# A change to a kernel

A Trainium2 kernel in raw Bass. Each change is traced through the code before it is run; then its result is given, and at the end why.

## The inputs

From the reference program:

~~~python
kernel_name = 'mk_flamingo_gated_d1_seqx_r4_3ddd8d'
~~~

The reference program's inputs, by name, type and shape:

~~~text
x: float32 [4, 512, 512]
ctx_2048: float32 [4, 1601, 512]
g_xattn: float32 [1]
g_ffn: float32 [1]
L0_ffn_w_gate: float32 [1408, 512]
L0_ffn_w_up: float32 [1408, 512]
L0_ffn_w_down: float32 [512, 1408]
L0_ffn_up_reorder_index: int32 [512]
L0_ffn_down_reorder_index: int32 [1408]
~~~

## The kernel

This version passes the check below.

~~~python
import concourse.bass as bass
from concourse import mybir
from contextlib import ExitStack
def flamingo_gated_block(nc, x_d, ctx_d, gx_d, gf_d, wg_d, wu_d, wd_d, didx_d, out_d):
    nc.disable_value_cache = True
    f32, f16, bf16, i32 = mybir.dt.float32, mybir.dt.float16, mybir.dt.bfloat16, mybir.dt.int32
    ALU = mybir.AluOpType
    ACT = mybir.ActivationFunctionType
    AX = mybir.AxisListType
    B, S, D = x_d.shape
    SK = ctx_d.shape[1]
    I = wg_d.shape[0]
    P = 128
    H = 16
    HD = D // H
    SCALE = HD ** -0.5
    MASKED = -10000.0
    QT = S // P
    NG, GH = 4, 4
    NEAR = SK - S
    NF = 9
    FL = NEAR // NF
    NT = NF + QT
    KT = [(FL * t, FL) for t in range(NF)] + [(NEAR + P * i, P) for i in range(QT)]
    ST = 3 * HD + 1
    IT = I // P
    DC = D // P
    GC = 4
    CW = I // GC
    FP8_MAX = 448.0
    EXP_BITS = 0x7F800000
    MIN_EXP, ROUND = 2.0 ** -6, 1.5 * 2.0 ** 20
    NEG = -1.0e30
    EPS = 1e-5
    VW = 2 * HD + 1
    LAG = 3
    MAX_AT = 14
    UNITS = GH * NT
    CH = 52
    on_dve = [n % 4 == 1 for n in range(NG * UNITS)]
    low_at = [sum(on_dve[m] == on_dve[n] for m in range(n + 1)) for n in range(NG * UNITS)]
    DVE_LOW = sum(on_dve)
    POOL_LOW = NG * UNITS - DVE_LOW
    assert NF * FL == NEAR and IT * P == I
    chunks = []
    for hh in range(GH):
        for qt in range(QT):
            end = NEAR + P * (qt + 1)
            for c in range((end + 511) // 512):
                chunks.append((hh, qt, c, 512 * c, min(512 * c + 512, end)))
    assert len(chunks) == CH
    with ExitStack() as ctx:
        def sb(name, shape, dt=f32):
            return ctx.enter_context(nc.sbuf_tensor(name, shape, dt))
        def sem(name):
            return ctx.enter_context(nc.semaphore(name))
        idf = sb("idf", [P, P])
        idh = sb("idh", [P, P], f16)
        idb = sb("idb", [P, P], bf16)
        onesf = sb("onesf", [P, P])
        later = sb("later", [P, P])
        maskT = sb("maskT", [P, P], bf16)
        floor = sb("floor", [P, GH, QT])
        count = sb("count", [P, QT])
        cneg = sb("cneg", [P, 1])
        half = sb("half", [P, QT])
        gates = sb("gates", [1, 2])
        tg = sb("tg", [P, 2])
        idx = sb("idx", [P, IT], i32)
        wgu = sb("wgu", [P, DC, 2 * I], bf16)
        wdn = sb("wdn", [P, IT, D], bf16)
        wsb = sb("wsb", [P, 2 * I])
        wdb = sb("wdb", [P, D])
        xs = sb("xs", [P, QT, D])
        ctxt = sb("ctxt", [P, NT, D])
        vst = sb("vst", [P, NT, H, VW], f16)
        kTh = sb("kTh", [P, NG, SK], f16)
        kTl = sb("kTl", [P, NG, SK], f16)
        qTh = sb("qTh", [P, NG, S], f16)
        qTl = sb("qTl", [P, NG, S], f16)
        kst = [sb(f"kst{i}", [ST, GH, SK], f16) for i in range(2)]
        qst = [sb(f"qst{i}", [ST, GH, S], f16) for i in range(2)]
        suf = sb("suf", [P, QT, D])
        NP, NL = 6, 4
        pr = sb("pr", [P, NP, S])
        prh = pr[:, :, :].bitcast(bf16).rearrange("p n (s two) -> p n s two", two=2)[:, :, :, 1]
        prl = sb("prl", [P, NL, S], f16)
        oT = sb("oT", [VW, S])
        stat = sb("stat", [P, QT, 6])
        mv = sb("mv", [P, QT, 2])
        ve = sb("ve", [P, QT])
        rstd = sb("rstd", [P, QT])
        mch = sb("mch", [P, GH, QT, 4])
        mg = sb("mg", [P, GH, QT])
        m16 = sb("m16", [P, 2, GH, QT], f16)
        mrow = sb("mrow", [GH, 2, S], f16)
        w = sb("w", [P, 2, GH, QT])
        cmb = sb("cmb", [P, 2, QT, HD])
        den = sb("den", [P, 3, QT])
        qtT = prl[:, 0:3, :].bitcast(bf16).rearrange("p a b -> p (a b)")[:, 0:IT * P].rearrange("p (c n) -> p c n", c=IT)
        qxT = sb("qxT", [P, DC, P], bf16)
        sc = sb("sc", [P, 8])
        flat = ctxt[:, :, :].rearrange("p t d -> p (t d)")
        t_g, t_u, t_v, t_m = (flat[:, i * I:(i + 1) * I] for i in range(4))
        t_q = flat[:, 4 * I:4 * I + I // 2].bitcast(bf16)
        wring = [flat[:, i * D:(i + 1) * D] for i in range(2)]
        wdt = t_u[:, 0:I]
        diag = flat[:, 4 * I + I // 2:4 * I + I // 2 + P]
        ps = ctx.enter_context(nc.psum_tensor("ps", [P, 8, 512], f32))
        def bank16(n, dt):
            return ps[:, n, :].bitcast(dt)
        consts, gin, idx_in = sem("consts"), sem("gin"), sem("idx_in")
        gate_mm, gate_th = sem("gate_mm"), sem("gate_th")
        wrow_in = [sem("wrow_in0"), sem("wrow_in1")]
        wdn_in, wq_ready, wT_mm, wT_sb, wrow_used = (sem(n) for n in ("wdn_in", "wq_ready", "wT_mm", "wT_sb", "wrow_used"))
        dve_s = sem("dve_s")
        x_in, ctx_in = sem("x_in"), sem("ctx_in")
        var_ready, rstd_ready = sem("var_ready"), sem("rstd_ready")
        xl_ready, tp_mm, hi_done, lo_done = sem("xl_ready"), sem("tp_mm"), sem("hi_done"), sem("lo_done")
        vh_done, low_pool, low_dve = sem("vh_done"), sem("low_pool"), sem("low_dve")
        vst_done, suf_mm, suf_done = sem("vst_done"), sem("suf_mm"), sem("suf_done")
        stk = [sem("stk0"), sem("stk1")]
        mx_mm, mx_red, m_ready, mT_mm, mrow_ready = (sem(n) for n in ("mx_mm", "mx_red", "m_ready", "mT_mm", "mrow_ready"))
        mrow_in = [sem("mrow_in0"), sem("mrow_in1")]
        w_done, qk_mm, ex_done, pv_done = sem("w_done"), sem("qk_mm"), sem("ex_done"), sem("pv_done")
        o_ev, o_tr, o_done = sem("o_ev"), sem("o_tr"), sem("o_done")
        qx_ready, qxT_mm, qxT_sb = sem("qx_ready"), sem("qxT_mm"), sem("qxT_sb")
        gu_mm, g_sc, th_done, gu_used = sem("gu_mm"), sem("g_sc"), sem("th_done"), sem("gu_used")
        qt_ready, qtT_mm, qtT_sb, dn_mm = sem("qt_ready"), sem("qtT_mm"), sem("qtT_sb"), sem("dn_mm")
        y_done, out_st = sem("y_done"), sem("out_st")
        NTP = QT + NT
        STK = 6 * GH * 16
        XT = QT * 16
        NJ = 2 * IT + DC
        block = ctx.enter_context(nc.Block())
        def put_shift(sp, b, g):
            sp.wait_ge(mrow_ready, b * NG + g + 1)
            for hh in range(GH):
                sp.dma_start(qst[g % 2][ST - 1:ST, hh, :], mrow[hh:hh + 1, g % 2, :]).then_inc(mrow_in[g % 2], 16)
        def put_stacks(sp, b, g):
            if g >= 2:
                sp.wait_ge(pv_done, b * NG * UNITS + (g - 1) * UNITS)
            for part, (kp, qp) in enumerate(((kTh, qTh), (kTl, qTh), (kTh, qTl))):
                to = slice(HD * part, HD * part + HD)
                for r in range(GH):
                    rows = slice(HD * r, HD * r + HD)
                    sp.dma_start(kst[g % 2][to, r, :], kp[rows, g, :]).then_inc(stk[g % 2], 16)
                    sp.dma_start(qst[g % 2][to, r, :], qp[rows, g, :]).then_inc(stk[g % 2], 16)
        @block.sync
        def _(sp):
            sp.dma_start(idx[:, :], didx_d.rearrange("(p t) -> p t", t=IT)).then_inc(idx_in, 16)
            sp.dma_start(gates[0:1, 0:1], gx_d.rearrange("(a n) -> a n", a=1)).then_inc(gin, 16)
            sp.dma_start(gates[0:1, 1:2], gf_d.rearrange("(a n) -> a n", a=1)).then_inc(gin, 16)
            for o in range(DC):
                sp.wait_ge(wrow_used, 2 * IT + o)
                sp.dma_start(wdt, wd_d[o * P:(o + 1) * P, :]).then_inc(wdn_in, 16)
            sp.wait_ge(wT_sb, NJ)
            with sp.Fori(0, B) as b:
                sp.dma_start(xs[:, :, :], x_d[b].rearrange("(t p) d -> p t d", p=P)).then_inc(x_in, 16)
                sp.dma_start(ctxt[0:FL, 0:NF, :], ctx_d[b, 0:NEAR, :].rearrange("(t p) d -> p t d", p=FL)).then_inc(ctx_in, 16)
                sp.dma_start(ctxt[:, NF:NT, :], ctx_d[b, NEAR:SK, :].rearrange("(t p) d -> p t d", p=P)).then_inc(ctx_in, 16)
                sp.wait_ge(hi_done, b * NTP + NTP)
                sp.wait_ge(lo_done, b * NTP + NTP)
                put_stacks(sp, b, 0)
                put_stacks(sp, b, 1)
                put_shift(sp, b, 0)
                put_shift(sp, b, 1)
                for g in range(2, NG):
                    put_stacks(sp, b, g)
                    put_shift(sp, b, g)
                for qt in range(QT):
                    sp.wait_ge(y_done, b * QT + qt + 1)
                    sp.dma_start(out_d[b, qt * P:(qt + 1) * P, :], xs[:, qt, :]).then_inc(out_st, 16)
                sp.wait_ge(out_st, b * XT + XT)
                sp.nop(nofuse=True)
        @block.gpsimd
        def _(pool):
            nc.gpsimd.memset(idf[:, :], 0.0).then_inc(consts, 1)
            pool.wait_ge(consts, 1)
            nc.gpsimd.memset(onesf[:, :], 1.0).then_inc(consts, 1)
            pool.wait_ge(consts, 2)
            nc.gpsimd.memset(maskT[:, :], 0.0).then_inc(consts, 1)
            pool.wait_ge(consts, 3)
            nc.gpsimd.memset(floor[:, :, :], MASKED / SCALE).then_inc(consts, 1)
            pool.wait_ge(consts, 4)
            nc.gpsimd.memset(cneg[:, :], MASKED).then_inc(consts, 1)
            pool.wait_ge(consts, 5)
            nc.gpsimd.memset(half[:, :], -0.5).then_inc(consts, 1)
            pool.wait_ge(consts, 6)
            nc.gpsimd.memset(vst[:, :, :, 2 * HD:VW], 1.0).then_inc(consts, 1)
            pool.wait_ge(consts, 7)
            nc.gpsimd.memset(kst[0][ST - 1:ST, :, :], 1.0).then_inc(consts, 1)
            pool.wait_ge(consts, 8)
            nc.gpsimd.memset(kst[1][ST - 1:ST, :, :], 1.0).then_inc(consts, 1)
            pool.wait_ge(consts, 9)
            nc.gpsimd.memset(mch[:, :, :, :], -3.0e38).then_inc(consts, 1)
            pool.wait_ge(consts, 10)
            nc.gpsimd.iota(count[:, :], [[-P, QT]], base=S - 1, channel_multiplier=-1,
                           allow_small_or_imprecise_dtypes=True).then_inc(consts, 1)
            pool.wait_ge(consts, 11)
            nc.gpsimd.affine_select(out=idf[:, :], in_=idf[:, :], compare_op=ALU.not_equal, fill=1.0, base=0,
                                    pattern=[[-1, P]], channel_multiplier=1).then_inc(consts, 1)
            pool.wait_ge(consts, 12)
            nc.gpsimd.affine_select(out=maskT[:, :], in_=maskT[:, :], compare_op=ALU.is_ge, fill=NEG, base=0,
                                    pattern=[[1, P]], channel_multiplier=-1).then_inc(consts, 1)
            pool.wait_ge(consts, 13)
            nc.gpsimd.affine_select(out=later[:, :], in_=onesf[:, :], compare_op=ALU.is_gt, fill=0.0, base=0,
                                    pattern=[[-1, P]], channel_multiplier=1).then_inc(consts, 1)
            pool.wait_ge(consts, 14)
            nc.gpsimd.affine_select(out=floor[:, :, :], in_=floor[:, :, :], compare_op=ALU.is_gt, fill=-3.0e38,
                                    base=S - 1, pattern=[[0, GH], [-P, QT]], channel_multiplier=-1).then_inc(consts, 1)
            pool.wait_ge(consts, 15)
            nc.gpsimd.tensor_copy(idh[:, :], idf[:, :]).then_inc(consts, 1)
            pool.wait_ge(consts, 16)
            nc.gpsimd.tensor_copy(idb[:, :], idf[:, :]).then_inc(consts, 1)
            pool.wait_ge(consts, 17)
            pool.wait_ge(idx_in, 16)
            for j in range(2 * IT):
                if j >= 2:
                    pool.wait_ge(wrow_used, j - 1)
                nc.gpsimd.indirect_dma_start(
                    out=wring[j % 2], out_offset=None, in_=(wg_d if j % 2 == 0 else wu_d)[:, :],
                    in_offset=bass.IndirectOffsetOnAxis(ap=idx[:, j // 2:j // 2 + 1], axis=0)).then_inc(wrow_in[j % 2], 16)
            with pool.Fori(0, B) as b:
                pool.wait_ge(var_ready, 2 * b + 1)
                nc.gpsimd.tensor_tensor(rstd[:, :], ve[:, :], half[:, :], ALU.pow).then_inc(rstd_ready, 1)
                for t, (k0, kn) in enumerate(KT):
                    pool.wait_ge(vh_done, b * NT + t + 1)
                    nc.gpsimd.tensor_tensor(vst[0:kn, t, :, HD:2 * HD],
                                            ctxt[0:kn, t, :].rearrange("p (h d) -> p h d", h=H),
                                            vst[0:kn, t, :, 0:HD], ALU.subtract).then_inc(vst_done, 1)
                for n in range(NG * UNITS):
                    if on_dve[n]:
                        continue
                    t = n % NT
                    q0 = max(0, t - NF) * P
                    kn = KT[t][1]
                    if n >= NL:
                        pool.wait_ge(pv_done, b * NG * UNITS + n - NL + 1)
                    pool.wait_ge(ex_done, b * NG * UNITS + n + 1)
                    nc.gpsimd.tensor_tensor(prl[0:kn, n % NL, q0:S], pr[0:kn, n % NP, q0:S], prh[0:kn, n % NP, q0:S],
                                            ALU.subtract).then_inc(low_pool, 1)
                pool.wait_ge(var_ready, 2 * b + 2)
                nc.gpsimd.tensor_tensor(rstd[:, :], ve[:, :], half[:, :], ALU.pow).then_inc(rstd_ready, 1)
        def act_shift(act, b, g):
            act.wait_ge(m_ready, b * NG + g + 1)
            nc.scalar.activation(w[:, g % 2, :, :], m16[:, g % 2, :, :], ACT.Exp, bias=cneg[:, 0:1],
                                 scale=SCALE).then_inc(w_done, 1)
            act.wait_ge(mT_mm, b * NG + g + 1)
            if g >= 2:
                act.wait_ge(mrow_in[g % 2], b * 2 * GH * 16 + (g // 2) * GH * 16)
            nc.scalar.copy(mrow[:, g % 2, :], bank16(7, f16)[0:GH, 0:S]).then_inc(mrow_ready, 1)
        def act_out(act, b, h):
            act.wait_ge(pv_done, b * NG * UNITS + (h + 1) * NT)
            if h >= 1:
                act.wait_ge(o_tr, b * H + h)
            nc.scalar.copy(oT[:, :], ps[0:VW, 2 + h % 2, :]).then_inc(o_ev, 1)
        @block.scalar
        def _(act):
            act.wait_ge(consts, 17)
            act.wait_ge(gate_mm, 1)
            nc.scalar.activation(tg[:, :], ps[:, 3, 0:2], ACT.Tanh).then_inc(gate_th, 1)
            for j in range(NJ):
                act.wait_ge(wT_mm, j + 1)
                if j < 2 * IT:
                    t, c0 = j // 2, (j % 2) * I
                    nc.scalar.copy(wgu[:, :, c0 + t * P:c0 + (t + 1) * P],
                                   bank16(6, bf16)[:, 0:D].rearrange("p (c n) -> p c n", c=DC))
                    nc.scalar.copy(wsb[:, c0 + t * P:c0 + (t + 1) * P], ps[:, 4, 0:P]).then_inc(wT_sb, 1)
                else:
                    o = j - 2 * IT
                    nc.scalar.copy(wdn[:, 0:8, o * P:(o + 1) * P],
                                   bank16(6, bf16).rearrange("p (c n) -> p c n", c=8))
                    nc.scalar.copy(wdn[:, 8:IT, o * P:(o + 1) * P],
                                   bank16(7, bf16)[:, 0:(IT - 8) * P].rearrange("p (c n) -> p c n", n=P))
                    nc.scalar.copy(wdb[:, o * P:(o + 1) * P], ps[:, 4, 0:P]).then_inc(wT_sb, 1)
            with act.Fori(0, B) as b:
                for i in range(NTP):
                    act.wait_ge(tp_mm, b * NTP + i + 1)
                    src = ps[:, 6 + i % 2, :].rearrange("p (g n) -> p g n", g=NG)
                    if i < QT:
                        nc.scalar.copy(qTh[:, :, i * P:(i + 1) * P], src).then_inc(hi_done, 1)
                    else:
                        k0, kn = KT[i - QT]
                        nc.scalar.copy(kTh[:, :, k0:k0 + kn], src[:, :, 0:kn]).then_inc(hi_done, 1)
                for t, (k0, kn) in enumerate(KT):
                    nc.scalar.copy(vst[0:kn, t, :, 0:HD],
                                   ctxt[0:kn, t, :].rearrange("p (h d) -> p h d", h=H)).then_inc(vh_done, 1)
                for qt in range(QT):
                    act.wait_ge(suf_mm, b * QT + qt + 1)
                    nc.scalar.copy(suf[:, qt, :], ps[:, 2 + qt % 2, :]).then_inc(suf_done, 1)
                act_shift(act, b, 0)
                for g in range(NG):
                    for u in range(UNITS):
                        hh, t = divmod(u, NT)
                        q0 = max(0, t - NF) * P
                        kn = KT[t][1]
                        n = g * UNITS + u
                        act.wait_ge(qk_mm, b * NG * UNITS + n + 1)
                        if n >= NP:
                            act.wait_ge(pv_done, b * NG * UNITS + n - NP + 1)
                        nc.scalar.activation(pr[0:kn, n % NP, q0:S], ps[0:kn, n % 2, q0:S], ACT.Exp,
                                             scale=SCALE).then_inc(ex_done, 1)
                        if u == MAX_AT + CH // 2 + 2 and g + 1 < NG:
                            act_shift(act, b, g + 1)
                        if t == LAG and n >= NT:
                            act_out(act, b, g * GH + hh - 1)
                act_out(act, b, H - 1)
                for qt in range(QT):
                    act.wait_ge(qxT_mm, b * QT + qt + 1)
                    nc.scalar.copy(qxT[:, :, :], bank16(6, bf16)[:, 0:D].rearrange("p (c n) -> p c n", c=DC)).then_inc(qxT_sb, 1)
                    for c in range(GC):
                        n = qt * GC + c
                        act.wait_ge(g_sc, b * QT * GC + n + 1)
                        nc.scalar.activation(t_v[:, c * CW:(c + 1) * CW], t_g[:, c * CW:(c + 1) * CW], ACT.Tanh,
                                             scale=0.5).then_inc(th_done, 1)
                    act.wait_ge(qtT_mm, b * QT + qt + 1)
                    nc.scalar.copy(qtT[:, 0:8, :], bank16(6, bf16).rearrange("p (c n) -> p c n", c=8))
                    nc.scalar.copy(qtT[:, 8:IT, :],
                                   bank16(7, bf16)[:, 0:(IT - 8) * P].rearrange("p (c n) -> p c n", n=P)).then_inc(qtT_sb, 1)
        def max_chunk(pe, b, g, j):
            hh, qt, c, k0, k1 = chunks[j]
            n = g * CH + j
            if j == 0:
                pe.wait_ge(stk[g % 2], b * 2 * STK + (g // 2 + 1) * STK)
            if n >= 2:
                pe.wait_ge(mx_red, b * NG * CH + n - 1)
            bank = 4 + n % 2
            d0 = NEAR + P * qt
            lo, hi = max(k0, d0), min(k1, d0 + P)
            last = nc.tensor.matmul(ps[:, bank, 0:k1 - k0], qst[g % 2][0:ST - 1, hh, qt * P:(qt + 1) * P],
                                    kst[g % 2][0:ST - 1, hh, k0:k1], start=True, stop=(hi <= lo))
            if hi > lo:
                last = nc.tensor.matmul(ps[:, bank, lo - k0:hi - k0], maskT[:, :], idb[:, lo - d0:hi - d0],
                                        start=False, stop=True)
            last.then_inc(mx_mm, 1)
        def shift_rows(pe, b, g):
            pe.wait_ge(m_ready, b * NG + g + 1)
            for qt in range(QT):
                last = nc.tensor.transpose(bank16(7, f16)[0:GH, qt * P:(qt + 1) * P], m16[:, g % 2, :, qt], idh[:, :])
            last.then_inc(mT_mm, 1)
        def score_unit(pe, b, g, u):
            hh, t = divmod(u, NT)
            k0, kn = KT[t]
            n = g * UNITS + u
            q0 = max(0, t - NF) * P
            if n >= 2:
                pe.wait_ge(ex_done, b * NG * UNITS + n - 1)
            last = nc.tensor.matmul(ps[0:kn, n % 2, q0:S], kst[g % 2][:, hh, k0:k0 + kn], qst[g % 2][:, hh, q0:S],
                                    start=True, stop=(t < NF))
            if t >= NF:
                last = nc.tensor.matmul(ps[:, n % 2, q0:q0 + P], idb[:, :], maskT[:, :], start=False, stop=True)
            last.then_inc(qk_mm, 1)
        def value_unit(pe, b, g, u):
            hh, t = divmod(u, NT)
            kn = KT[t][1]
            n = g * UNITS + u
            h = g * GH + hh
            q0 = max(0, t - NF) * P
            if t == 0 and h >= 2:
                pe.wait_ge(o_ev, b * H + h - 1)
            if on_dve[n]:
                pe.wait_ge(low_dve, b * DVE_LOW + low_at[n])
            else:
                pe.wait_ge(low_pool, b * POOL_LOW + low_at[n])
            for part, exps in enumerate((prh[0:kn, n % NP, q0:S], prl[0:kn, n % NL, q0:S])):
                last = nc.tensor.matmul(ps[0:VW, 2 + h % 2, q0:S], vst[0:kn, t, h, :], exps,
                                        start=(t == 0 and part == 0), stop=(t == NT - 1 and part == 1))
            last.then_inc(pv_done, 1)
        def turn_out(pe, b, h):
            pe.wait_ge(o_ev, b * H + h + 1)
            if h >= 1:
                pe.wait_ge(o_done, b * H + h)
            pe.nop(nofuse=True)
            for qt in range(QT):
                last = nc.tensor.transpose(ps[:, 6, qt * VW:(qt + 1) * VW],
                                           oT[:, qt * P:(qt + 1) * P], idf[0:VW, 0:VW])
            last.then_inc(o_tr, 1)
        def ffn_tile(pe, b, qt):
            pe.wait_ge(qx_ready, b * QT + qt + 1)
            for c in range(DC):
                last = nc.tensor.transpose(bank16(6, bf16)[:, c * P:(c + 1) * P], t_q[:, c * P:(c + 1) * P], idb[:, :])
            last.then_inc(qxT_mm, 1)
            pe.wait_ge(qxT_sb, b * QT + qt + 1)
            for c in range(GC):
                n = qt * GC + c
                if n >= 2:
                    pe.wait_ge(gu_used, b * QT * GC + n - 1)
                for side in range(2):
                    for k in range(DC):
                        last = nc.tensor.matmul(ps[:, 2 * (n % 2) + side, 0:CW], qxT[:, k, :],
                                                wgu[:, k, side * I + c * CW:side * I + (c + 1) * CW],
                                                start=(k == 0), stop=(k == DC - 1))
                last.then_inc(gu_mm, 1)
            pe.wait_ge(qt_ready, b * QT + qt + 1)
            for c in range(IT):
                last = nc.tensor.transpose(bank16(6 + c // 8, bf16)[:, (c % 8) * P:(c % 8 + 1) * P],
                                           t_q[:, c * P:(c + 1) * P], idb[:, :])
            last.then_inc(qtT_mm, 1)
            pe.wait_ge(qtT_sb, b * QT + qt + 1)
            if qt >= 1:
                pe.wait_ge(y_done, b * QT + qt)
            for c in range(IT):
                last = nc.tensor.matmul(ps[:, 4, :], qtT[:, c, :], wdn[:, c, :], start=(c == 0), stop=(c == IT - 1))
            last.then_inc(dn_mm, 1)
        @block.tensor
        def _(pe):
            pe.wait_ge(consts, 17)
            pe.wait_ge(gin, 32)
            nc.tensor.matmul(ps[:, 3, 0:2], onesf[0:1, :], gates[0:1, :], start=True, stop=True).then_inc(gate_mm, 1)
            for j in range(NJ):
                pe.wait_ge(wq_ready, j + 1)
                if j >= 1:
                    pe.wait_ge(wT_sb, j)
                quant = (t_q[:, 0:D].rearrange("p (c n) -> p c n", c=DC) if j < 2 * IT
                         else t_q.rearrange("p (n c) -> p c n", c=IT))
                for c in range(DC if j < 2 * IT else IT):
                    nc.tensor.transpose(bank16(6 + c // 8, bf16)[:, (c % 8) * P:(c % 8 + 1) * P],
                                        quant[:, c, :], idb[:, :])
                nc.tensor.matmul(ps[:, 4, 0:P], onesf[:, :], diag, start=True, stop=True).then_inc(wT_mm, 1)
            with pe.Fori(0, B) as b:
                for i in range(NTP):
                    if i < QT:
                        pe.wait_ge(xl_ready, b * QT + i + 1)
                        src, kn = pr[:, i % 2, :], P
                    else:
                        if i == QT:
                            pe.wait_ge(ctx_in, b * 32 + 32)
                        kn = KT[i - QT][1]
                        src = ctxt[0:kn, i - QT, :]
                    if i >= 2:
                        pe.wait_ge(lo_done, b * NTP + i - 1)
                    for g in range(NG):
                        last = nc.tensor.transpose(ps[:, 6 + i % 2, g * P:g * P + kn], src[:, g * P:(g + 1) * P],
                                                   idf[0:kn, 0:kn])
                    last.then_inc(tp_mm, 1)
                for qt in range(QT):
                    if qt >= 2:
                        pe.wait_ge(suf_done, b * QT + qt - 1)
                    for i in range(qt, QT):
                        last = nc.tensor.matmul(ps[:, 2 + qt % 2, :], (later if i == qt else onesf)[:, :],
                                                ctxt[:, NF + i, :], start=(i == qt), stop=(i == QT - 1))
                    last.then_inc(suf_mm, 1)
                pe.wait_ge(suf_done, b * QT + QT)
                pe.wait_ge(vst_done, b * NT + NT)
                for j in range(CH):
                    max_chunk(pe, b, 0, j)
                shift_rows(pe, b, 0)
                for g in range(NG):
                    pe.wait_ge(mrow_in[g % 2], b * 2 * GH * 16 + (g // 2 + 1) * GH * 16)
                    for u in range(UNITS + LAG):
                        if u < UNITS:
                            score_unit(pe, b, g, u)
                            if g + 1 < NG and 0 <= u - MAX_AT < CH // 2:
                                max_chunk(pe, b, g + 1, 2 * (u - MAX_AT))
                                max_chunk(pe, b, g + 1, 2 * (u - MAX_AT) + 1)
                            if g + 1 < NG and u == MAX_AT + CH // 2 + 2:
                                shift_rows(pe, b, g + 1)
                        if u >= LAG:
                            value_unit(pe, b, g, u - LAG)
                        if u < UNITS and u % NT == LAG + 3 and g * GH + u // NT >= 1:
                            turn_out(pe, b, g * GH + u // NT - 1)
                turn_out(pe, b, H - 1)
                for qt in range(QT):
                    ffn_tile(pe, b, qt)
        class Steps:
            def __init__(self, dve, base):
                self.dve, self.base, self.n = dve, base, 0
            def step(self, ins):
                ins.then_inc(dve_s, 1)
                self.n += 1
                return ins
            def settle(self):
                self.dve.wait_ge(dve_s, self.base + self.n)
        def round_fp8(s, out, v, m):
            s.settle()
            s.step(nc.vector.tensor_scalar(m.bitcast(i32), v.bitcast(i32), EXP_BITS, None, ALU.bitwise_and))
            s.settle()
            s.step(nc.vector.tensor_scalar(m, m, MIN_EXP, ROUND, ALU.max, ALU.mult))
            s.settle()
            s.step(nc.vector.tensor_tensor(v, v, m, ALU.add))
            s.settle()
            return nc.vector.tensor_tensor(out, v, m, ALU.subtract)
        BATCH_STEPS = 2 * 2 * QT + 2 * NG + 8 * H + 20 * QT
        def norm_stats(dve, s, b, which):
            for qt in range(QT):
                s.step(nc.vector.bn_stats(stat[:, qt, :], xs[:, qt, :]))
            s.settle()
            dve.nop(nofuse=True)
            for qt in range(QT):
                s.step(nc.vector.bn_aggr(mv[:, qt, :], stat[:, qt, :]))
            s.settle()
            nc.vector.tensor_scalar(ve[:, :], mv[:, :, 1], EPS, None, ALU.add).then_inc(var_ready, 1)
            dve.wait_ge(rstd_ready, 2 * b + which + 1)
        def max_reduce(dve, s, b, g, j):
            hh, qt, c, k0, k1 = chunks[j]
            n = g * CH + j
            dve.wait_ge(mx_mm, b * NG * CH + n + 1)
            nc.vector.tensor_reduce(mch[:, hh, qt, c:c + 1], ps[:, 4 + n % 2, 0:k1 - k0], AX.X, ALU.max).then_inc(mx_red, 1)
        def low_part(dve, b, n):
            t = n % NT
            q0, kn = max(0, t - NF) * P, KT[t][1]
            if n >= NL:
                dve.wait_ge(pv_done, b * NG * UNITS + n - NL + 1)
            dve.wait_ge(ex_done, b * NG * UNITS + n + 1)
            nc.vector.tensor_tensor(prl[0:kn, n % NL, q0:S], pr[0:kn, n % NP, q0:S], prh[0:kn, n % NP, q0:S],
                                    ALU.subtract).then_inc(low_dve, 1)
        def max_finish(dve, s, b, g):
            dve.wait_ge(mx_red, b * NG * CH + (g + 1) * CH)
            if g >= 1:
                dve.wait_ge(m_ready, b * NG + g)
            s.step(nc.vector.tensor_reduce(mg[:, :, :], mch[:, :, :, :], AX.X, ALU.max))
            s.settle()
            s.step(nc.vector.tensor_tensor(mg[:, :, :], mg[:, :, :], floor[:, :, :], ALU.max))
            s.settle()
            nc.vector.tensor_scalar(m16[:, g % 2, :, :], mg[:, :, :], -1.0, None, ALU.mult).then_inc(m_ready, 1)
        def join_out(dve, s, b, h):
            g, hh = divmod(h, GH)
            cols = slice(h * HD, (h + 1) * HD)
            ww = w[:, g % 2, hh, :]
            got = ps[:, 6, 0:QT * VW].rearrange("p (t d) -> p t d", t=QT)
            wide = [P, QT, HD]
            dve.wait_ge(w_done, b * NG + g + 1)
            s.settle()
            s.step(nc.vector.tensor_tensor(den[:, 0, :], ww, count[:, :], ALU.mult))
            s.step(nc.vector.tensor_tensor(cmb[:, 0, :, :], suf[:, :, cols], ww.unsqueeze(2).broadcast_to(wide), ALU.mult))
            dve.wait_ge(o_tr, b * H + h + 1)
            s.settle()
            s.step(nc.vector.tensor_tensor(den[:, 1, :], den[:, 0, :], got[:, :, 2 * HD], ALU.add))
            s.step(nc.vector.tensor_tensor(cmb[:, 1, :, :], cmb[:, 0, :, :], got[:, :, 0:HD], ALU.add))
            s.settle()
            nc.vector.tensor_tensor(cmb[:, 1, :, :], cmb[:, 1, :, :], got[:, :, HD:2 * HD], ALU.add).then_inc(o_done, 1)
            s.settle()
            s.step(nc.vector.reciprocal(den[:, 2, :], den[:, 1, :]))
            s.settle()
            s.step(nc.vector.tensor_scalar(den[:, 0, :], den[:, 2, :], tg[:, 0:1], None, ALU.mult))
            s.settle()
            dve.wait_ge(o_done, b * H + h + 1)
            s.step(nc.vector.tensor_tensor(cmb[:, 0, :, :], cmb[:, 1, :, :],
                                           den[:, 0, :].unsqueeze(2).broadcast_to(wide), ALU.mult))
            s.settle()
            s.step(nc.vector.tensor_tensor(xs[:, :, cols], xs[:, :, cols], cmb[:, 0, :, :], ALU.add))
        def ffn_rows(dve, s, b, qt):
            xc, v = pr[:, 0, :], pr[:, 1, :]
            if qt >= 1:
                dve.wait_ge(y_done, b * QT + qt)
            s.step(nc.vector.tensor_scalar(xc, xs[:, qt, :], mv[:, qt, 0:1], rstd[:, qt:qt + 1], ALU.subtract, ALU.mult))
            s.settle()
            s.step(nc.vector.tensor_reduce(sc[:, 0:1], xc, AX.X, ALU.max, apply_absolute_value=True))
            s.settle()
            s.step(nc.vector.tensor_scalar(sc[:, 1:2], sc[:, 0:1], 1.0 / FP8_MAX, None, ALU.mult))
            s.settle()
            s.step(nc.vector.reciprocal(sc[:, 2:3], sc[:, 1:2]))
            s.step(nc.vector.tensor_scalar(sc[:, 3:4], sc[:, 1:2], 0.5, None, ALU.mult))
            s.settle()
            s.step(nc.vector.tensor_scalar(v, xc, sc[:, 2:3], None, ALU.mult))
            round_fp8(s, t_q[:, 0:D], v, t_m[:, 0:D]).then_inc(qx_ready, 1)
            for c in range(GC):
                n = qt * GC + c
                cols = slice(c * CW, (c + 1) * CW)
                dve.wait_ge(gu_mm, b * QT * GC + n + 1)
                nc.vector.scalar_tensor_tensor(t_g[:, cols], ps[:, 2 * (n % 2), 0:CW], sc[:, 1:2], wsb[:, cols],
                                               ALU.mult, ALU.mult).then_inc(g_sc, 1)
                nc.vector.scalar_tensor_tensor(t_u[:, cols], ps[:, 2 * (n % 2) + 1, 0:CW], sc[:, 3:4],
                                               wsb[:, I + c * CW:I + (c + 1) * CW], ALU.mult, ALU.mult).then_inc(gu_used, 1)
            dve.wait_ge(th_done, b * QT * GC + (qt + 1) * GC)
            dve.wait_ge(g_sc, b * QT * GC + (qt + 1) * GC)
            s.step(nc.vector.scalar_tensor_tensor(t_v, t_v, 1.0, t_g, ALU.add, ALU.mult))
            dve.wait_ge(gu_used, b * QT * GC + (qt + 1) * GC)
            s.settle()
            s.step(nc.vector.tensor_tensor(t_v, t_v, t_u, ALU.mult))
            s.settle()
            s.step(nc.vector.tensor_reduce(sc[:, 4:5], t_v, AX.X, ALU.max, apply_absolute_value=True))
            s.settle()
            s.step(nc.vector.tensor_scalar(sc[:, 5:6], sc[:, 4:5], 1.0 / FP8_MAX, None, ALU.mult))
            s.settle()
            s.step(nc.vector.reciprocal(sc[:, 6:7], sc[:, 5:6]))
            s.step(nc.vector.tensor_scalar(sc[:, 7:8], sc[:, 5:6], tg[:, 1:2], None, ALU.mult))
            s.settle()
            s.step(nc.vector.tensor_scalar(t_v, t_v, sc[:, 6:7], None, ALU.mult))
            round_fp8(s, t_q, t_v, t_m).then_inc(qt_ready, 1)
            dve.wait_ge(dn_mm, b * QT + qt + 1)
            s.step(nc.vector.scalar_tensor_tensor(t_m[:, 0:D], ps[:, 4, :], sc[:, 7:8], wdb[:, :], ALU.mult, ALU.mult))
            s.settle()
            nc.vector.tensor_tensor(xs[:, qt, :], xs[:, qt, :], t_m[:, 0:D], ALU.add).then_inc(y_done, 1)
        @block.vector
        def _(dve):
            dve.wait_ge(consts, 17)
            s = Steps(dve, 0)
            for j in range(NJ):
                if j < 2 * IT:
                    dve.wait_ge(wrow_in[j % 2], 16 * (j // 2 + 1))
                    rows, n = wring[j % 2], D
                else:
                    dve.wait_ge(wdn_in, 16 * (j - 2 * IT + 1))
                    rows, n = wdt, I
                if j >= 1:
                    dve.wait_ge(wT_mm, j)
                v, m = t_v[:, 0:n], t_m[:, 0:n]
                s.step(nc.vector.tensor_reduce(sc[:, 0:1], rows, AX.X, ALU.max, apply_absolute_value=True))
                s.settle()
                s.step(nc.vector.tensor_scalar(sc[:, 1:2], sc[:, 0:1], 1.0 / FP8_MAX, None, ALU.mult))
                s.settle()
                s.step(nc.vector.reciprocal(sc[:, 2:3], sc[:, 1:2]))
                s.settle()
                s.step(nc.vector.tensor_scalar(diag, idf[:, :], sc[:, 1:2], None, ALU.mult))
                nc.vector.tensor_scalar(v, rows, sc[:, 2:3], None, ALU.mult).then_inc(wrow_used, 1)
                dve.wait_ge(wrow_used, j + 1)
                round_fp8(s, t_q[:, 0:n], v, m).then_inc(wq_ready, 1)
            setup = s.n
            with dve.Fori(0, B) as b:
                s = Steps(dve, b * BATCH_STEPS + setup)
                dve.wait_ge(x_in, b * 16 + 16)
                norm_stats(dve, s, b, 0)
                for qt in range(QT):
                    if qt >= 2:
                        dve.wait_ge(tp_mm, b * NTP + qt - 1)
                    nc.vector.tensor_scalar(pr[:, qt % 2, :], xs[:, qt, :], mv[:, qt, 0:1], rstd[:, qt:qt + 1],
                                            ALU.subtract, ALU.mult).then_inc(xl_ready, 1)
                for i in range(NTP):
                    dve.wait_ge(hi_done, b * NTP + i + 1)
                    src = ps[:, 6 + i % 2, :].rearrange("p (g n) -> p g n", g=NG)
                    if i < QT:
                        hi, lo, kn = qTh[:, :, i * P:(i + 1) * P], qTl[:, :, i * P:(i + 1) * P], P
                    else:
                        k0, kn = KT[i - QT]
                        hi, lo = kTh[:, :, k0:k0 + kn], kTl[:, :, k0:k0 + kn]
                    nc.vector.tensor_tensor(lo, src[:, :, 0:kn], hi, ALU.subtract).then_inc(lo_done, 1)
                for j in range(CH):
                    max_reduce(dve, s, b, 0, j)
                max_finish(dve, s, b, 0)
                dve.wait_ge(suf_done, b * QT + QT)
                dve.wait_ge(gate_th, 1)
                for g in range(NG):
                    for u in range(UNITS):
                        if g + 1 < NG and 0 <= u - MAX_AT < CH // 2:
                            max_reduce(dve, s, b, g + 1, 2 * (u - MAX_AT))
                            max_reduce(dve, s, b, g + 1, 2 * (u - MAX_AT) + 1)
                        if g + 1 < NG and u == MAX_AT + CH // 2:
                            max_finish(dve, s, b, g + 1)
                        if u >= 1 and on_dve[g * UNITS + u - 1]:
                            low_part(dve, b, g * UNITS + u - 1)
                        if u % NT == LAG + 4 and g * GH + u // NT >= 1:
                            join_out(dve, s, b, g * GH + u // NT - 1)
                join_out(dve, s, b, H - 1)
                s.settle()
                norm_stats(dve, s, b, 1)
                for qt in range(QT):
                    ffn_rows(dve, s, b, qt)
                assert s.n == BATCH_STEPS, s.n
_INS = ['x', 'ctx_2048', 'g_xattn', 'g_ffn', 'L0_ffn_w_gate', 'L0_ffn_w_up', 'L0_ffn_w_down', 'L0_ffn_down_reorder_index']
def kernel(**inputs):
    import numpy as np
    import concourse.bacc as bacc
    from concourse import mybir as mb
    from concourse.bass_utils import run_bass_kernel_spmd as run
    nc = bacc.Bacc("TRN2", target_bir_lowering=False, num_devices=1)
    arrays, args = {}, []
    for name in _INS:
        a = np.ascontiguousarray(inputs[name])
        arrays[f"in_{name}"] = a
        args.append(nc.dram_tensor(f"in_{name}", a.shape, mb.dt.from_np(a.dtype), kind="ExternalInput").ap())
    out = nc.dram_tensor("out_0", inputs['x'].shape, mb.dt.float32, kind="ExternalOutput").ap()
    flamingo_gated_block(nc, *args, out)
    r = run(nc, [arrays], core_ids=[0])
    return r.results[0]["out_0"]
~~~

## The check

Each version is built for the chip and then run in the instruction-level simulator with its race detector on. The run must end, and the outputs must be finite and agree with the reference within bounds. A version can fail by a data race, a semaphore race, a deadlock, NaN or inf, wrong values, a read of memory that it has not written, or a refusal by the build. The simulator fills memory that was never written with NaN and refuses most reads of bytes that still belong to an earlier tile.

## Change 1, to the kernel above

~~~diff
--- before.py
+++ after.py
@@ -37,7 +37,8 @@
     MAX_AT = 14
     UNITS = GH * NT
     CH = 52
-    on_dve = [n % 4 == 1 for n in range(NG * UNITS)]
+    on_dve = [n % 2 == 1 and (n // UNITS == NG - 1 or not MAX_AT <= n % UNITS < MAX_AT + CH // 2)
+              for n in range(NG * UNITS)]
     low_at = [sum(on_dve[m] == on_dve[n] for m in range(n + 1)) for n in range(NG * UNITS)]
     DVE_LOW = sum(on_dve)
     POOL_LOW = NG * UNITS - DVE_LOW
~~~

### Trace

1. The diff has one hunk, redefining the list `on_dve`. Before, it selected `n % 4 == 1`. Now it selects odd `n` when the group is the last one, or when `n % UNITS` lies outside `[MAX_AT, MAX_AT + CH // 2)`. Through it move `low_at`, `DVE_LOW`, `POOL_LOW`, the split of writes into `prl`, and the counts of `low_dve` and `low_pool`. No buffer, bank or shape changes.

2. Sizes. Scores fill `ps[..., q0:S]` in a 512-wide bank, so S is at most 512 and QT at most 4. `assert len(chunks) == CH` needs 13 chunks per head, while `mch` has 4 places per query tile. QT = 3 gives at most 12, so QT = 4, NT = 13 and UNITS = 52. There are 208 units per batch.

3. New split. 52 is even, so the parity of n equals the parity of u. For g = 0..2 the chosen u are 1,3,...,13 (7 of them) and 41,43,...,51 (6), together 13. For g = 3 all 26 odd u are chosen. DVE_LOW = 3*13 + 26 = 65 and POOL_LOW = 143. The old split gave 52 and 156.

4. Can two engines write one `prl` slot without order? Slot is `n % NL`. Both writers wait `pv_done >= ... n - NL + 1` and `ex_done >= ... n + 1`. For n = 5 on the vector engine that is pv_done 2, so unit 1, the slot's former user, is consumed. The wait does not depend on which engine wrote before, so the slot is protected. The operands are those the vector engine used already, in SBUF, in the same shapes.

5. Do the vector engine's other duties in the window cross with the new work? At u = 14 it runs `max_reduce` for chunks 0 and 1, then `low_part` for 13, which needs ex_done 14 and pv_done 10. TensorE has issued value unit 9 at its u = 12 and score 13 at u = 13, before the chunk matmuls of u = 14. Value unit 13 comes at u = 16. Chunks 2 and 3 at u = 15 need only the reductions of u = 14. No cycle forms there. At u = 46, `low_part` for 45 precedes `join_out`; the turn for that join is issued at TensorE's u = 45 and value unit 45 only at u = 48, so this also closes.

6. Does every selected unit get its `low_part`? The vector loop is `for u in range(UNITS)` with `if u >= 1 and on_dve[g * UNITS + u - 1]` and `low_part(dve, b, g * UNITS + u - 1)`. First trip u = 0 emits nothing. u = 2 emits unit 1. A middle trip, u = 42, emits 41. The last trip, u = 51, tests unit 50, which is even. Unit 51 is tested by no trip: the next group's u = 0 fails `u >= 1`, and its u = 1 tests unit 52.

7. Was unit 51 selected earlier? 51 % 4 = 3, and 103, 155 and 207 also leave 3, so the old list never chose the last unit of a group. The new list chooses 51: it is odd and outside 14..39.

8. Does GpSimd produce it instead? Its loop has `if on_dve[n]: continue`, so it skips 51. Nobody writes `prl` slot 51 % 4 = 3 for that unit.

9. What does TensorE do? In group 0 of batch 0, `value_unit` for u = 51 runs `pe.wait_ge(low_dve, b * DVE_LOW + low_at[n])` with low_at[51] = 13. The vector engine has made 7 + 5 = 12 increments (1..13, then 41..49).

10. Could the next group's first increment satisfy the wait, leaving stale data rather than a stop? The thirteenth increment belongs to unit 53, issued at g = 1, u = 2. It waits `ex_done >= 54`. ScalarE makes the 54th exponential only after `qk_mm >= 54`. TensorE issues score 53 inside the g = 1 loop, while value unit 51 is issued at u = 54 of the g = 0 loop `range(UNITS + LAG)`, before it. TensorE waits for the vector engine, the vector engine for ScalarE, and ScalarE for TensorE.

11. Can anyone else break it? `low_dve` is incremented only in `low_part`. GpSimd at n = 52 waits ex_done 53, which also needs a score from group 1. Sync is behind `pv_done` 52 for the stacks of group 2. No engine can advance.

12. Weighing: the stop is reached on every schedule, in group 0 of the first batch, before any output is written. The unwritten slot of step 8 is never read because the wait holds TensorE. Slot reuse and the window order close. The forecast is a deadlock at `low_dve` 13 with the count at 12.

Verdict before the run: it deadlocks (chance of passing: 2 in 100).

### Result

The version deadlocked.

~~~text
DeadlockException: Deadlock detected!
simulate(): machine quiescent with 11 timeline(s) still parked — deadlock:
  Core 0: ACT waits for PE, PE waits for DVE, DVE waits for ACT.
  The program has branches, so an instruction said to be still to come may never run.
  Core 0: ACT is stuck at I-18030 (FusedRegOps, just before kernel.py:303): qk_mm (Sem137) is 52 and must be >= 53. PE I-7277 (Matmult, kernel.py:350) adds 1 on each pass of its loop, and PE is stuck in that loop at I-8559; 207 more instructions would add to it.
  Core 0: PE is stuck at I-8559 (Matmult, kernel.py:368): low_dve (Sem123) is 12 and must be >= 13. DVE I-13658 (TensorTensor, kernel.py:507) adds 1 on each pass of its loop, and DVE is stuck in that loop at I-14449; 60 more instructions would add to it.
  Core 0: DVE is stuck at I-14449 (TensorTensor, kernel.py:507): ex_done (Sem138) is 52 and must be >= 54. ACT I-2903 (Activation, kernel.py:303) adds 1 on each pass of its loop, and ACT is stuck in that loop at I-18030; 207 more instructions would add to it.
  Core 0: PL is stuck at I-1099 (TensorTensor, kernel.py:242): ex_done (Sem138) is 52 and must be >= 53. 
~~~

## Trying a fix

Steps 6 to 10 already found this. PE is stuck at `low_dve` 12 of 13, the count of `low_at[51]`; DVE has passed on to unit 53 and wants `ex_done` 54, while ACT wants `qk_mm` 53. A repair must supply unit 51's `low_part` before the next group begins.

~~~diff
--- before.py
+++ after.py
@@ -644,4 +644,6 @@
                         if u % NT == LAG + 4 and g * GH + u // NT >= 1:
                             join_out(dve, s, b, g * GH + u // NT - 1)
+                    if on_dve[(g + 1) * UNITS - 1]:
+                        low_part(dve, b, (g + 1) * UNITS - 1)
                 join_out(dve, s, b, H - 1)
                 s.settle()
~~~

Each group now ends with its own unit 51, 103, 155 or 207, so a batch makes all 65 increments in the order of `low_at`. Unit 51 needs `pv_done` 48 and `ex_done` 52; value unit 47 and score 51 both precede value unit 51 on TensorE. Unit 207 precedes the last `join_out`. `BATCH_STEPS` is untouched. The remaining risk is a race hidden by the stop, from denser `low_dve` increments; they stay in one engine's order, so it weighs little. Chance of passing: 92 in 100.

The patched version passed the check.

The run confirms that each selected unit now gets its `low_part` and that the check finds no second fault behind the stop; the patched version was not run on a chip. The patch cures the fault: the missing bytes are written, with no waits beyond those of `low_part` itself, and the whole new split stays. Excluding each group's last unit in `on_dve` would also mend it (not run), handing those four units back to GpSimd. So a repair need not supply unit 51's `low_part` before the next group begins, as the text before the patch said it must; the vector engine could also make it at the start of the next group's loop, before unit 53's.

## Why change 1 failed

The rule comes from the code: every unit that `on_dve` selects must get one `low_part`, because GpSimd skips it. What protected the vector loop, which works one unit behind, was the old list: `n % 4 == 1` never chose the last unit of a group.

A chip would hang too (not run): the Trainium skill's "Debugging Trainium Hangs" lists unsatisfiable semaphore waits as a cause.

The trace in hindsight. Steps 6 to 9 decided it, and they hold; step 10 holds as well, since it ruled out that the next group's increment could let the wait through. The doubts closed in steps 4 and 5, slot reuse and the `max_chunk` window, are supported by the patched version, which passed with the same selection and the same split of 65 and 143.

To carry over. When a selection list that divides work between two engines changes, check that each engine's loop reaches every index now given to it, the last one of each group above all where a loop runs one behind (`u - 1`).
